# A change to a kernel

A Trainium2 kernel in raw Bass. Each change is traced through the code before it is run; then its result is given, and at the end why.

## The inputs

The reference program's inputs, by name, type and shape:

~~~text
L0_attn_a_x: float32 [16, 512, 128]
L0_attn_a_w_in: float32 [384, 128]
L0_attn_a_b_in: float32 [384]
L0_attn_a_w_out: float32 [128, 128]
L0_attn_a_b_out: float32 [128]
L0_attn_b_Wqkv: float32 [384, 128]
L0_attn_b_Wo: float32 [128, 128]
L0_attn_b_log_xi: float32 [16]
L0_attn_b_pi_gate_logit: float32 [16]
L0_attn_b_e_gate_logit: float32 [16]
L0_ffn_gate_w: float32 [16, 128]
L0_ffn_Wg: float32 [16, 256, 128]
L0_ffn_Wu: float32 [16, 256, 128]
L0_ffn_Wd: float32 [16, 128, 256]
L0_ffn_Ws_g: float32 [256, 128]
L0_ffn_Ws_u: float32 [256, 128]
L0_ffn_Ws_d: float32 [128, 256]
~~~

## The kernel

This version passes the check below. Parts that the changes do not touch are left out, as marked.

~~~python
from contextlib import ExitStack
import math
import numpy as np
import concourse.bass as bass
from concourse import mybir
F32 = mybir.dt.float32
BF16 = mybir.dt.bfloat16
U32 = mybir.dt.uint32
I32 = mybir.dt.int32
ALU = mybir.AluOpType
ACT = mybir.ActivationFunctionType
AX = mybir.AxisListType
P = 128
B, N, D = 16, 512, 128
H, DH = 16, 8
T = N // P
# ... lines 17 to 19 left out
MASKED = -1.0e30
STRIDE_A, SEG_A = 4, 64
SLOT = 64
# ... lines 23 to 29 stand in the diff
        return
    eng.wait_ge(sem, value)
def need_apart(eng, sem, value, least):
    if isinstance(value, int):
        return need(eng, sem, value)
    at = eng.to_reg(value)
    eng.wait_ge(sem, least)
    eng.wait_ge(sem, at)
class Count:
    def __init__(self, sem, per_turn):
        self.sem, self.per_turn = sem, per_turn
    def turn(self, i):
        self.base, self.n = self.per_turn * i, 0
    def add(self, ins):
        ins.then_inc(self.sem, 1)
        self.n += 1
    def wait(self, eng):
        eng.wait_ge(self.sem, self.base + self.n)
    def wait_apart(self, eng):
        need_apart(eng, self.sem, self.base + self.n, self.n)
    def end(self, what):
        assert self.n == self.per_turn, (what, self.n, self.per_turn)
def live(m, count):
    return not isinstance(m, int) or 0 <= m < count
def pipeline(eng, body, count, peel, drain):
    for n in range(peel):
        body(n, n % 2, n // 2)
    with eng.Fori(peel // 2, count // 2) as j:
        body(2 * j, 0, j)
        body(2 * j + 1, 1, j)
    for n in range(count, count + drain):
        body(n, n % 2, n // 2)
def moe_block(nc, tag, src, dst, xn_dram, gate_w, w_exp, w_sh, wd_sh):
# ... lines 63 to 66 left out
    with ExitStack() as ctx:
        def sb(name, shape, dt=F32):
            return ctx.enter_context(nc.sbuf_tensor(f"{tag}_{name}", shape, dt))
        def sem(name):
            return ctx.enter_context(nc.semaphore(f"{tag}_{name}"))
        ps = ctx.enter_context(nc.psum_tensor(f"{tag}_ps", [P, 8, 512], F32))
        ident = sb("ident", [P, P])
# ... lines 74 to 83 left out
        xnT = sb("xnT", [P, 2, N])
# ... lines 85 to 105 left out
        pool_setup = sem("pool_setup")
        vchain = sem("vchain")
# ... lines 108 to 176 left out
        def _(pool):
            nc.gpsimd.memset(ident[:], 0.0).then_inc(pool_setup, 1)
            nc.gpsimd.memset(expo[:], -0.5).then_inc(pool_setup, 1)
            nc.gpsimd.iota(roff_i[:], [[0, 1]], base=0, channel_multiplier=1).then_inc(pool_setup, 1)
            pool.wait_ge(pool_setup, 3)
            nc.gpsimd.affine_select(out=ident[:], in_=ident[:], compare_op=ALU.not_equal, fill=1.0, base=0,
                                    pattern=[[-1, P]], channel_multiplier=1).then_inc(pool_setup, 1)
# ... lines 184 to 210 left out
        def _(act):
            def shared_step(n, s, half):
# ... lines 213 to 216 left out
                nc.scalar.activation(xnT[:, s, :], ps[:, 0, :], ACT.Copy).then_inc(xnT_ready, 1)
                for j in range(FJ):
                    act.wait_ge(gu_done, FJ * n + j + 1)
                    need(act, h_ready, FJ * (n - 1) + j + 1)
                    nc.scalar.activation(gel[:, j, :], ps[:, 2 + 2 * j, :], ACT.Gelu).then_inc(gelu_done, 1)
# ... lines 222 to 224 left out
            def expert_step(n, s, half):
# ... lines 226 to 229 left out
                nc.scalar.activation(xgT[:, s, :].rearrange("p (a c) -> p a c", a=2), ps[:, 0:2, :], ACT.Copy)\
                    .then_inc(xgT_ready, 1)
                for u in range(UNITS):
# ... lines 233 to 235 left out
                    elif n == 0:
                        act.wait_ge(h_ready, FJ * B)
                    nc.scalar.activation(gel[:, u % 2, :], ps[:, 2 + 2 * (u % 2), :], ACT.Gelu).then_inc(e_gelu, 1)
            pipeline(act, expert_step, E, 2, 0)
        @block.tensor
        def _(pe):
            pe.wait_ge(pool_setup, 4)
            pe.wait_ge(consts_loaded, 48)
            def shared_step(n, s, half):
# ... lines 245 to 251 left out
                if live(m, B):
                    pe.wait_ge(h_ready, FJ * (m + 1))
                    need(pe, y_ready, m - 1)
                    for t in range(T):
                        for j in range(FJ):
                            last = nc.tensor.matmul(ps[:, 6 + ms, t * D:(t + 1) * D],
# ... lines 258 to 260 left out
                if live(n, B):
                    pe.wait_ge(xnT_ready, n + 1)
                    need(pe, logits_read, n)
                    for t in range(T):
                        last = nc.tensor.matmul(ps[:, 1, t * E:(t + 1) * E], xnT[:, s, t * P:(t + 1) * P], gw[:],
                                                start=True, stop=True)
                    last.then_inc(logits_done, 1)
                    for j in range(FJ):
                        need(pe, h_ready, FJ * (n - 1) + j + 1)
                        for half_w in range(2):
                            last = nc.tensor.matmul(ps[:, 2 + 2 * j + half_w, :],
                                                    wsh[:, half_w * FE + j * P:half_w * FE + (j + 1) * P],
                                                    xnT[:, s, :], start=True, stop=True)
# ... lines 274 to 276 left out
            for g in range(2):
                for t in range(T):
                    last = nc.tensor.transpose(ps[:, g, t * P:(t + 1) * P], pr[:, g, t, :], ident[:])
            last.then_inc(rows_turned, 1)
            pe.wait_ge(top_ready, 1)
            for g in range(2):
                nc.tensor.transpose(ps[:, 2, g * P:(g + 1) * P],
                                    topd[:, g, :, :].rearrange("p a c -> p (a c)"), ident[:])
                last = nc.tensor.transpose(ps[:, 3, g * P:(g + 1) * P],
                                           posd[:, g, :, :].rearrange("p a c -> p (a c)"), ident[:])
            last.then_inc(top_turned, 1)
            def expert_step(n, s, half):
                if live(n, E):
# ... lines 290 to 293 left out
                    for k in range(PAIRS):
                        last = nc.tensor.transpose(ps[:, k // 4, (k % 4) * P:(k % 4 + 1) * P], xg[:, s, k, :],
                                                   ident[:])
                    last.then_inc(e_turned, 1)
                m, ms = n - 1, 1 - s
                if live(m, E):
                    pe.wait_ge(e_h, UNITS * (m + 1))
                    need(pe, eo_ready, m)
                    for k in range(PAIRS):
                        for j in range(FJ):
                            last = nc.tensor.matmul(ps[:, 6 + k // 4, (k % 4) * D:(k % 4 + 1) * D],
# ... lines 305 to 308 left out
                if live(n, E):
                    pe.wait_ge(xgT_ready, n + 1)
                    pe.wait_ge(w_loaded[s], 16 * (half + 1))
                    for u in range(UNITS):
# ... lines 313 to 315 left out
                        for half_w in range(2):
                            last = nc.tensor.matmul(ps[:, 2 + 2 * (u % 2) + half_w, :],
# ... lines 318 to 322 left out
        def _(dve):
            chain = Count(vchain, 2 * T)
            def shared_step(n, s, half):
                if live(n, B):
                    chain.turn(n)
                    dve.wait_ge(x_loaded, 16 * (n + 1))
                    for t in range(T):
                        chain.add(nc.vector.bn_stats(stats[:, s, t, :], xr[:, bass.ds(n * T + t, 1), :]
                                                     .rearrange("p a d -> p (a d)")))
                    chain.wait_apart(dve)
                    for t in range(T):
                        chain.add(nc.vector.bn_aggr(mv[:, s, t, :], stats[:, s, t, :]))
                    chain.wait(dve)
# ... lines 336 to 345 left out
                    chain.end("normalisation")
                m, ms = n - 1, 1 - s
                if live(m, B):
                    dve.wait_ge(logits_done, m + 1)
                    nc.vector.tensor_copy(lg[:, bass.ds(m * T, T), :],
                                          ps[:, 1, 0:T * E].rearrange("p (t e) -> p t e", e=E))\
                        .then_inc(logits_read, 1)
                    need(dve, down_done, m - 1)
                    for j in range(FJ):
                        dve.wait_ge(gelu_done, FJ * m + j + 1)
                        nc.vector.tensor_tensor(hT[:, ms, j, 0:512], gel[:, j, :], ps[:, 3 + 2 * j, :], ALU.mult)\
                            .then_inc(h_ready, 1)
                m, ms = n - 2, s
                if live(m, B):
# ... lines 360 to 362 left out
                    nc.vector.tensor_tensor(y[:, ms, :, :], ps[:, 6 + ms, :].rearrange("p (t d) -> p t d", d=D),
                                            xr[:, bass.ds(m * T, T), :], ALU.add).then_inc(y_ready, 1)
            pipeline(dve, shared_step, B, 4, 2)
            at = [2 * T * B]
            def link(ins):
                ins.then_inc(vchain, 1)
                at[0] += 1
                dve.wait_ge(vchain, at[0])
# ... lines 371 to 385 left out
            dve.wait_ge(pool_setup, 4)
# ... lines 387 to 391 left out
            link(nc.vector.tensor_copy(rows[:], ps[:, 0:2, :]))
            for r in range(CAP // 8):
                at8 = slice(8 * r, 8 * r + 8)
                for g in range(2):
                    last = nc.vector.max(top[:, g, at8], rows[:, g, :])
                    last.then_inc(vchain, 1)
                    at[0] += 1
                for g in range(2):
                    dve.wait_ge(vchain, at[0] - 1 + g)
                    nc.vector.max_index(pos[:, g, at8], top[:, g, at8], rows[:, g, :]).then_inc(vchain, 1)
                at[0] += 2
                if r < CAP // 8 - 1:
                    for g in range(2):
                        dve.wait_ge(vchain, at[0] - 1 + g)
                        nc.vector.match_replace(rows[:, g, :], top[:, g, at8], rows[:, g, :], -1.0)\
                            .then_inc(vchain, 1)
                    at[0] += 2
                dve.wait_ge(vchain, at[0])
# ... lines 410 to 416 left out
            for g in range(2):
                for a in range(2):
                    rows_a = slice(a * CAP, (a + 1) * CAP)
                    for bank, out in ((2, weight), (3, tok_v)):
                        v = ps[rows_a, bank, g * P:(g + 1) * P].rearrange("p (k a e) -> p a e k", a=2, e=E)
# ... lines 422 to 424 left out
            def expert_step(n, s, half):
                m, ms = n - 1, 1 - s
                if live(m, E):
# ... lines 428 to 430 left out
                    for c in range(2):
                        last = nc.vector.tensor_tensor(
                            eo[:, ms, 4 * c:4 * c + 4, :], ps[:, 6 + c, :].rearrange("p (k d) -> p k d", d=D),
# ... lines 434 to 436 left out
                if live(n, E):
                    need(dve, e_down, n - 1)
                    for u in range(UNITS):
                        a, j = u // FJ, u % FJ
                        dve.wait_ge(e_gelu, UNITS * n + u + 1)
                        nc.vector.tensor_tensor(hT[:, s, j, a * 512:(a + 1) * 512], gel[:, u % 2, :],
                                                ps[:, 3 + 2 * (u % 2), :], ALU.mult).then_inc(e_h, 1)
            pipeline(dve, expert_step, E, 4, 2)
class Step:
    def __init__(self, i, odd, now, before, filled0, read0, first_slot, least=None):
        self.i, self.odd, self.now, self.before = i, odd, now, before
        self.filled0, self.read0, self.first_slot = filled0, read0, first_slot
        self.least = least or self
        self.uses = [u for u in now if u[1]]
        self.uses_before = [u for u in before if u[1]]
        self.at = {label: k for k, (label, _) in enumerate(self.uses)}
    def slot(self, label):
        return (self.first_slot + self.at[label]) % 3
    def filled(self, label):
        return self.filled0 + self.at[label] + 1
    def read(self, label):
        k = self.at[label]
        reader = self.uses[k][1]
        return reader, self.read0[reader] + sum(r == reader for _, r in self.uses[:k + 1])
    def read_before(self, label):
        k = [u[0] for u in self.uses_before].index(label)
        reader = self.uses_before[k][1]
        return reader, self.read0[reader] - sum(r == reader for _, r in self.uses_before[k + 1:])
    def freed(self, label):
        k = self.at[label] - 3
        if k >= 0:
            return self.read(self.uses[k][0])
        if len(self.uses_before) + k >= 0:
            return self.read_before(self.uses_before[k][0])
        return None
def attention_block(nc, tag, src, dst, turns, w_qkv, w_o, causal_tiles, bias=None, gates=None, keep=None):
# ... lines 473 to 478 stand in the diff
    for half in range(2):
        for t in range(T):
            n_keys = P * len(seen(t))
            pitch = {128: 128, 256: 256}.get(n_keys, 512)
# ... lines 483 to 485 left out
    for s in range(SETS):
        heads = range(4 * s, 4 * s + 4)
        if whole:
# ... lines 489 to 493 left out
    where = {(h, k): (g, col) for g, parts in enumerate(exp_groups) for h, k, col in parts}
    NG, NM = len(exp_groups), len(max_groups)
    GS = NG // SETS
    RING = 2 * GS
    max_half, exp_half = NM // 2, NG // 2
    split_at, turn_at = (9, 14) if whole else (4, 7)
    LEAD = 3
    def events(i):
        x, m, e, f = (0 <= i + d < turns for d in (2, 1, 0, -1))
        out = []
        def add(stage, *named):
            if stage:
# ... lines 506 to 534 stand in the diff
        return out
    loop_pairs = max(0, (turns - 4) // 2)
    def counts(i):
        uses = [r for _, r in events(i) if r]
        return {"filled": len(uses), **{r: uses.count(r) for r in ("act", "dve")}}
    def step_of(i):
        before = [counts(j) for j in range(-2, i)]
        total = {key: sum(c[key] for c in before) for key in ("filled", "act", "dve")}
        return Step(i, i % 2, events(i), events(i - 1), total["filled"], total, total["filled"] % 3)
    def step_in_loop(n, odd):
        least, full = step_of(2 + odd), counts(2)
        ahead = {key: least.read0[key] + 2 * full[key] * (n - 1) for key in full}
        assert 2 * full["filled"] % 3 == 0
        return Step(2 * n + odd, odd, least.now, least.before, ahead["filled"], ahead, least.first_slot, least)
    def run(eng, work):
# ... lines 550 to 552 left out
        if loop_pairs:
            with eng.Fori(1, 1 + loop_pairs) as n:
# ... lines 555 to 558 left out
    with ExitStack() as ctx:
        def sb(name, shape, dt=F32):
            return ctx.enter_context(nc.sbuf_tensor(f"{tag}_{name}", shape, dt))
        def sem(name):
            return ctx.enter_context(nc.semaphore(f"{tag}_{name}"))
# ... lines 564 to 570 stand in the diff
        wo = sb("wo", [P, D])
        xr = sb("xr", [P, turns * T, D])
        stats = sb("stats", [P, T, 6])
# ... lines 574 to 578 left out
        xnT = sb("xnT", [P, T * P])
        qkv = sb("qkv", [P, 2, T, 3 * D])
        rest = sb("rest", [P, 2, T, D])
        stk = sb("stk", [P, 2, 2, T * H, SLOT], BF16)
# ... lines 583 to 592 stand in the diff
        y = sb("y", [P, T, D])
        consts_loaded = sem("consts_loaded")
        pool_setup = sem("pool_setup")
# ... lines 596 to 599 left out
        vchain = sem("vchain")
# ... lines 601 to 605 left out
        psum_filled = sem("psum_filled")
        psum_read = {"act": sem("psum_read_by_scalar"), "dve": sem("psum_read_by_vector")}
        v_copied = sem("v_copied")
# ... lines 609 to 615 stand in the diff
        y_free = sem("y_free")
        kept = sem("kept")
        y_stored = sem("y_stored")
        if whole:
            lin = sb("lin", [P, 3, H])
            gts = sb("gts", [P, 3, H])
            pos_i = sb("pos_i", [P, T], I32)
            posf = sb("posf", [P, T])
            freq = sb("freq", [P, DH // 2])
            th0 = sb("th0", [P, T, DH // 2])
            th = sb("th", [P, T, H, DH // 2])
            turnsf = sb("turnsf", [P, T * H * DH // 2])
            ang = sb("ang", [P, T * H * DH // 2])
            cs = sb("cs", [P, 2, T, 2, H * DH // 2])
            rot = sb("rot", [P, T, 2 * D])
            tmp = sb("tmp", [P, 4, T, D])
            dec = sb("dec", [P, T * H])
            decr = sb("decr", [P, 2, T * H])
        else:
            brow = sb("brow", [1, 4 * D])
            ones1 = sb("ones1", [1, P])
# ... lines 637 to 651 stand in the diff
                sp.dma_start(xr[:, bass.ds(j * T, T), :], src(j)).then_inc(x_loaded, 16)
            load(0)
            sp.dma_start(wqkv[:], w_qkv).then_inc(consts_loaded, 16)
            sp.dma_start(wo[:], w_o).then_inc(consts_loaded, 16)
            if whole:
                for c in range(3):
                    sp.dma_start(lin[:, c, :], gates[c].unsqueeze(0).to_broadcast([P, H]))\
# ... lines 659 to 664 left out
            def work(step):
                i = step.i
                for label, _ in step.now:
# ... lines 668 to 671 left out
                    elif label == "proj":
                        wait_read(sp, step, "proj")
# ... lines 674 to 679 left out
        @block.gpsimd
        def _(pool):
            nc.gpsimd.memset(expo[:], -0.5).then_inc(pool_setup, 1)
# ... lines 683 to 690 stand in the diff
            nc.gpsimd.affine_select(out=mask_q[:], in_=mask_q[:], compare_op=ALU.is_ge, fill=MASKED, base=0,
# ... lines 692 to 705 stand in the diff
                    value = float(np.float32(math.pi) ** np.float32(1.0 - 2 * f / DH))
# ... lines 707 to 715 stand in the diff
                i, j, odd = step.i, step.i + 2, step.odd
                labels = [label for label, _ in step.now]
                if "aggregate" in labels:
# ... lines 719 to 729 stand in the diff
                        pool.wait_ge(setup_done, 1)
                    chain.turn(j)
                    wait_read(pool, step, "qkv1")
                    even, one = (qkv[:, odd, :, bass.ds(o, D, step=2)] for o in range(2))
                    cos, sin = (cs[:, c, :, :, :].rearrange("p t a x -> p t (a x)") for c in range(2))
                    for c, (a, b) in enumerate(((even, cos), (one, sin), (even, sin), (one, cos))):
                        chain.add(nc.gpsimd.tensor_tensor(tmp[:, c, :, :], a, b, ALU.mult))
                    chain.wait(pool)
                    need(pool, split_done, j)
                    nc.gpsimd.tensor_tensor(rot[:, :, bass.ds(0, D, step=2)], tmp[:, 0, :, :], tmp[:, 1, :, :],
                                            ALU.subtract)
# ... lines 741 to 753 stand in the diff
            if whole:
                act.wait_ge(consts_loaded, 80)
                nc.scalar.activation(gts[:, :, :], lin[:, :, :], ACT.Exp, scale=-1.0).then_inc(setup_act, 1)
                for c in range(2):
                    act.wait_ge(setup_chain, ANGLE_STEPS[c])
                    nc.scalar.activation(cs[:, c, :, 0, :], ang[:].rearrange("p (t x) -> p t x", t=T), ACT.Sin)
                    nc.scalar.activation(cs[:, c, :, 1, :], ang[:].rearrange("p (t x) -> p t x", t=T), ACT.Sin)\
                        .then_inc(setup_act, 1)
# ... lines 762 to 772 stand in the diff
                    act.wait_ge(psum_filled, step.filled(label))
                    if label[:3] == "exp":
                        g = int(label[3:])
                        if g % GS == 0:
                            need(act, pv_done, SETS * i + g // GS - 1)
                        nc.scalar.activation(pT[:, g % RING, :], here, ACT.Exp, scale=SCALE)\
                            .then_inc(psum_read["act"], 1)
                    elif label[:3] == "qkv":
                        c = int(label[3:])
                        if c == 0:
                            need(act, v_copied, i + 1)
                            need(act, split_done, i + 1)
                        nc.scalar.activation(qkv[:, odd, 2 * c:2 * c + 2, :],
                                             here.rearrange("p (a x) -> p a x", a=2)[:, :, 0:3 * D],
                                             ACT.Copy).then_inc(psum_read["act"], 1)
                    elif label == "oT":
                        nc.scalar.activation(oT[:], here[:, 0:T * P], ACT.Copy).then_inc(psum_read["act"], 1)
                    else:
                        out, turn = {"k0": (kT, odd), "k1": (kT, 1 - odd), "r0": (qT, odd), "r1": (qT, odd)}[label]
                        c = int(label[1])
                        nc.scalar.activation(out[:, turn, 4 * c:4 * c + 4, :],
                                             here.bitcast(BF16).rearrange("p (a x) -> p a x", a=4),
                                             ACT.Copy).then_inc(psum_read["act"], 1)
            run(act, work)
        @block.tensor
        def _(pe):
            pe.wait_ge(pool_setup, POOL_SETUP[whole])
            pe.wait_ge(consts_loaded, 80 if whole else 48)
# ... lines 801 to 839 stand in the diff
                            for t in range(T):
                                at = ((pair % 4) * T + t) * P
                                last = nc.tensor.transpose(
                                    out.bitcast(BF16)[:, at:at + P],
# ... lines 844 to 855 stand in the diff
                            nc.tensor.matmul(out[:, col:col + n_keys], side(qT, 1 - odd, h, ROWS1, t * P, P),
                                             side(kT, 1 - odd, h, ROWS1, seen(t)[0] * P, n_keys),
                                             start=True, stop=False)
                            diag = col + n_keys - P
# ... lines 860 to 869 stand in the diff
                                             side(qT, odd, h, ROWS2, k * P, n_q), start=True, stop=False)
                            last = nc.tensor.matmul(out[:, col:col + P], identb[:], mask_k[:], start=False, stop=True)
                    elif kind == "xnT":
                        need_apart(pe, xn_ready, i + 3, least + 3)
# ... lines 874 to 881 stand in the diff
                            last = nc.tensor.matmul(part, xnT[:, t * P:(t + 1) * P], wqkv[:], start=True, stop=whole)
# ... lines 883 to 901 stand in the diff
                            if not whole:
                                last = nc.tensor.matmul(part, ones1[:], brow[0:1, 3 * D:4 * D],
# ... lines 904 to 907 left out
        def _(dve):
            if whole:
                at = [0]
                def link(ins):
                    ins.then_inc(setup_chain, 1)
                    at[0] += 1
                    dve.wait_ge(setup_chain, at[0])
# ... lines 915 to 917 left out
                dve.wait_ge(pool_setup, POOL_SETUP[whole])
                link(nc.vector.tensor_copy(posf[:], pos_i[:]))
                link(nc.vector.tensor_tensor(gts[:, 0, :], gts[:, 0, :], gts[:, 2, :], ALU.mult))
                dec_v = dec[:].rearrange("p (t h) -> p t h", h=H)
                link(nc.vector.tensor_tensor(dec_v, posf[:].unsqueeze(2).to_broadcast([P, T, H]),
                                             gts[:, 0:1, :].to_broadcast([P, T, H]), ALU.mult))
                link(nc.vector.tensor_scalar(dec[:], dec[:], 1.0 / SCALE, None, ALU.mult))
                k_dec = [[stk[:, turn, 1, :, DECAY_AT + c] for c in range(3)] for turn in range(2)]
# ... lines 926 to 931 left out
                link(nc.vector.tensor_tensor(th0[:, :, :], posf[:].unsqueeze(2).to_broadcast([P, T, DH // 2]),
                                             freq[:].unsqueeze(1).to_broadcast([P, T, DH // 2]), ALU.mult))
                for t in range(T):
                    link(nc.vector.tensor_tensor(th[:, t, :, :], th0[:, t:t + 1, :].to_broadcast([P, H, DH // 2]),
                                                 gts[:, 1, :].unsqueeze(2).to_broadcast([P, H, DH // 2]), ALU.mult))
# ... lines 937 to 939 left out
                for c, quarter in enumerate((0.25, 0.0)):
# ... lines 941 to 949 left out
                    assert at[0] == ANGLE_STEPS[c], at
                dve.wait_ge(setup_act, 3)
# ... lines 952 to 958 stand in the diff
                source = rot if whole else qkv[:, step.odd, :, :]
                def part(c, n):
                    return stk[:, step.odd, c, :, n * DH:(n + 1) * DH].rearrange("p (t h) e -> p t h e", h=H)
                def whole_value(c):
                    return source[:, :, c * D:(c + 1) * D].rearrange("p t (h e) -> p t h e", e=DH)
                def left(c):
                    return rest[:, c, :, :].rearrange("p t (h e) -> p t h e", e=DH)
                if c_step == 0:
                    if whole:
                        dve.wait_ge(rotated, step.i + 3)
                    else:
                        wait_read(dve, step, "qkv1")
                    if "r1" in step.at:
                        dve.wait_ge(psum_filled, step.filled("r1"))
                    for c in range(2):
                        chain.add(nc.vector.tensor_copy(part(c, 0), whole_value(c)))
                elif c_step == 1:
                    chain.wait(dve)
                    for c in range(2):
                        chain.add(nc.vector.tensor_tensor(left(c), whole_value(c), part(c, 0), ALU.subtract))
                elif c_step == 2:
                    chain.wait(dve)
                    for c in range(2):
                        chain.add(nc.vector.tensor_copy(part(c, 4), left(c)))
                else:
                    chain.wait(dve)
# ... lines 985 to 991 stand in the diff
                    return xr[:, bass.ds(j * T + t, 1), :].rearrange("p a d -> p (a d)")
                for label, reader in step.now:
                    if label == "stats":
                        chain.turn(j)
                        dve.wait_ge(x_loaded, 16 * (j + 1))
# ... lines 997 to 1003 stand in the diff
                        nc.vector.tensor_scalar(ve[:], mv[:, :, 1], EPS, None, ALU.add).then_inc(var_ready, 1)
                    elif label == "xn":
                        dve.wait_ge(rstd_ready, j + 1)
                        for t in range(T):
                            last = nc.vector.tensor_scalar(xn[:, t, :], tile(t), mv[:, t, 0:1], rstd[:, t:t + 1],
                                                           ALU.subtract, ALU.mult)
# ... lines 1010 to 1015 stand in the diff
                        wait_read(dve, step, f"max{NM - 1}")
                        neg_chain.add(nc.vector.tensor_scalar(mrest[:, 0, :], mx[:], -1.0, None, ALU.mult))
# ... lines 1018 to 1026 left out
                        neg_chain.end("maximum")
                    if reader != "dve":
# ... lines 1029 to 1031 left out
                    if label[:3] == "max":
                        t, h0, heads, n_keys, pitch = max_groups[int(label[3:])]
                        nc.vector.tensor_reduce(
                            mx[:, t * H + h0:t * H + h0 + heads].rearrange("p (x a) -> p a x", a=2),
                            here.rearrange("p (a x k) -> p a x k", a=2, k=pitch)[:, :, :, 0:n_keys],
                            AX.X, ALU.max).then_inc(psum_read["dve"], 1)
                    elif label == "xnT":
                        nc.vector.tensor_copy(xnT[:], here[:, 0:T * P]).then_inc(psum_read["dve"], 1)
                    elif label in ("q0", "q1"):
                        c, turn = (0, odd) if label == "q0" else (1, 1 - odd)
                        nc.vector.tensor_copy(qT[:, turn, 4 * c:4 * c + 4, :],
                                              here.bitcast(BF16).rearrange("p (a x) -> p a x", a=4))\
                            .then_inc(psum_read["dve"], 1)
                    elif label == "sums":
                        sums = here.rearrange("p (a x) -> p a x", a=2)[:, :, 0:T // 2 * H * (DH + 1)]\
                            .rearrange("p a (x e) -> p a x e", e=DH + 1)
                        sum_chain.turn(i - 1)
                        sum_chain.add(nc.vector.reciprocal(osum[:, :, :], sums[:, :, :, DH]))
                        sum_chain.wait(dve)
                        nc.vector.tensor_tensor(on[:, :, :].rearrange("p (a t) (h e) -> p a (t h) e", a=2, e=DH),
                                                sums[:, :, :, 0:DH],
                                                osum[:, :, :].unsqueeze(3).to_broadcast([P, 2, T // 2 * H, DH]),
                                                ALU.mult).then_inc(psum_read["dve"], 1)
                    elif label == "proj":
                        dve.wait_ge(y_free, i)
                        nc.vector.tensor_tensor(y[:, :, :], here[:, 0:T * D].rearrange("p (t d) -> p t d", d=D),
                                                xr[:, bass.ds((i - 1) * T, T), :], ALU.add)\
                            .then_inc(psum_read["dve"], 1)
# ... lines 1060 to 1099 left out
~~~

## The check

Each version is built for the chip and then run in the instruction-level simulator with its race detector on. The run must end, and the outputs must be finite and agree with the reference within bounds. A version can fail by a data race, a semaphore race, a deadlock, NaN or inf, wrong values, a read of memory that it has not written, or a refusal by the build. The simulator fills memory that was never written with NaN and refuses most reads of bytes that still belong to an earlier tile. The race detector takes semaphore waits and drains, with what follows from them, as order. Queue order serves between TensorE's matmuls and transposes, except in the row-tile case below; on another engine it does not order a compute instruction's write after an earlier compute instruction's read, whatever the distance. It also counts as data races, when nothing orders them, two engines on one PSUM bank and 32-partition quadrant, reads included; two matmuls from different row tiles of one tiling mode into one bank and quadrant; and two Pool instructions in which different Q7 cores both read or both write the same 16 partitions, the cores being counted from each operand's start partition. A wait on an engine's compute instruction covers its earlier compute instructions. Most reads of SBUF or PSUM bytes last written under another tensor's name are refused, padding included.

## Change 1, to the kernel above

~~~diff
--- before.py
+++ after.py
@@ -23,7 +23,7 @@
 DECAY_AT, MAX_AT = 6 * DH, 6 * DH + 3
 ROWS1, ROWS2 = MAX_AT, MAX_AT + 3
 ANGLE_STEPS = (25, 32)
-POOL_SETUP = {True: 21, False: 19}
+POOL_SETUP = {True: 26, False: 24}
 SCALE = 1.0 / math.sqrt(DH)
 def need(eng, sem, value):
     if isinstance(value, int) and value <= 0:
@@ -473,6 +473,8 @@
     whole = causal_tiles
     SETS = H // 4
     WIDE = P // 4
+    BANKS = ((0, 1, 2), (3,))
+    bank_of = {s: b for b, sets in enumerate(BANKS) for s in sets}
     seen = (lambda t: range(t + 1)) if whole else (lambda t: range(t, t + 1))
     askers = (lambda k: range(k, T)) if whole else (lambda k: range(k, k + 1))
     max_groups = []
@@ -506,29 +508,36 @@
                 out.extend(named)
         def max_group(g):
             add(m and g < NM, (f"max{g}", "dve"))
-        add(m, ("k1", "act"), ("q1", "dve"))
         max_group(0)
         add(x, ("stats", None))
+        add(f, ("pv30", None), ("ot0", None))
         max_group(1)
         add(x, ("aggregate", None))
-        add(e, ("r0", "act"), ("r1", "act"))
-        add(f, ("pv3", None))
+        add(f, ("pv31", None))
+        add(e, ("r0", "act"))
+        add(f, ("pv32", None))
         max_group(2)
         add(x, ("xn", None))
+        add(f, ("pv33", None))
         for g in range(NG):
             add(e, (f"exp{g}", "act"))
             max_group(g + LEAD)
-            add(f and g == 0, ("ot3", None))
+            add(f and g == 0, ("ot1", None))
+            add(m and g == 1, ("k1", "act"))
+            add(m and g == (2 if whole else 1), ("q1", "dve"))
+            add(e and g == (4 if whole else 1), ("r1", "act"))
             add(f and g == 1, ("sums", "dve"))
             add(x and g == 1, ("xnT", "dve"))
             add(f and g == 3, ("oT", "act"))
-            add(x and g == 2, ("qkv0", "act"), ("qkv1", "act"))
+            add(x and g == 2, ("qkv0", "act"))
+            add(x and g == 3, ("qkv1", "act"))
             add(f and g == 4, ("proj", "dve"))
             for s in range(SETS - 1):
-                add(e and g == GS * (s + 1) + 1, (f"pv{s}", None))
-                add(e and g == min(GS * (s + 1) + 3, NG - 1), (f"ot{s}", None))
+                for k in range(T):
+                    add(e and g == GS * (s + 1) + 1 + (k if whole else 0), (f"pv{s}{k}", None))
             for c in range(4):
                 add(x and g == min(split_at + c, NG - 1), (f"split{c}", None))
+            add(x and g == min(split_at + 4, NG - 1), ("stack", None))
             add(x and g == turn_at, ("k0", "act"))
             add(x and g == min(turn_at + 1, NG - 1), ("q0", "dve"))
         add(m, ("negative_max", None))
@@ -564,7 +573,7 @@
         ps = ctx.enter_context(nc.psum_tensor(f"{tag}_ps", [P, 8, 512], F32))
         ident = sb("ident", [P, P])
         identb = sb("identb", [P, P], BF16)
-        select = sb("select", [P, 4, DH + 1])
+        select = sb("select", [P, 3, 4, DH + 1])
         mask_q = sb("mask_q", [P, P], BF16)
         mask_k = sb("mask_k", [P, P], BF16)
         wqkv = sb("wqkv", [P, 3 * D])
@@ -583,10 +592,11 @@
         qT = sb("qT", [P, 2, H // 2, T * P], BF16)
         kT = sb("kT", [P, 2, H // 2, T * P], BF16)
         v1 = sb("v1", [P, T, H, WIDE])
+        v1_sets = [(4 * s, (DH + 1) * (s % 3)) for s in range(SETS)]
         mx = sb("mx", [P, T * H])
         mrest = sb("mrest", [P, 2, T * H])
         pT = sb("pT", [P, RING, 1024])
-        ot = sb("ot", [P, SETS, T * P])
+        ot = sb("ot", [P, 2, T * P])
         osum = sb("osum", [P, 2, T * H // 2])
         on = sb("on", [P, T, D])
         oT = sb("oT", [P, T * P])
@@ -609,7 +619,7 @@
         pool_chain = sem("pool_chain")
         rotated = sem("rotated")
         split_done = sem("split_done")
-        stack_ready = sem("stack_ready")
+        stack_ready = {"act": sem("q_stack_ready"), "dve": sem("k_stack_ready")}
         neg_max_ready = sem("neg_max_ready")
         pv_done = sem("pv_done")
         ot_copied = sem("ot_copied")
@@ -637,15 +647,9 @@
         block = ctx.enter_context(nc.Block())
         def slot(k):
             return ps[:, 2 * k:2 * k + 2, :].rearrange("p a c -> p (a c)")
-        def wait_for(eng, found, least, apart):
-            if found is None:
-                return
-            if apart:
-                need_apart(eng, psum_read[found[0]], found[1], least[1])
-            else:
-                eng.wait_ge(psum_read[found[0]], found[1])
-        def wait_read(eng, step, label, apart=False):
-            wait_for(eng, step.read(label), step.least.read(label), apart)
+        def wait_read(eng, step, label):
+            reader, count = step.read(label)
+            eng.wait_ge(psum_read[reader], count)
         @block.sync
         def _(sp):
             def load(j):
@@ -683,8 +687,9 @@
             nc.gpsimd.memset(ident[:], 0.0).then_inc(pool_setup, 1)
             nc.gpsimd.memset(mask_q[:], 0.0).then_inc(pool_setup, 1)
             nc.gpsimd.memset(mask_k[:], 0.0).then_inc(pool_setup, 1)
+            nc.gpsimd.memset(stk[:, :, :, :, MAX_AT:SLOT].rearrange("p a b n s -> p (a b n) s"), 0.0)\
+                .then_inc(pool_setup, 1)
             nc.gpsimd.memset(v1[:], 0.0).then_inc(pool_setup, 1)
-            nc.gpsimd.memset(stk[:], 0.0).then_inc(pool_setup, 1)
             pool.wait_ge(pool_setup, 6)
             nc.gpsimd.affine_select(out=ident[:], in_=ident[:], compare_op=ALU.not_equal, fill=1.0, base=0,
                                     pattern=[[-1, P]], channel_multiplier=1).then_inc(pool_setup, 1)
@@ -692,14 +697,18 @@
                                     pattern=[[-1, P]], channel_multiplier=1).then_inc(pool_setup, 1)
             nc.gpsimd.affine_select(out=mask_k[:], in_=mask_k[:], compare_op=ALU.is_ge, fill=MASKED, base=0,
                                     pattern=[[1, P]], channel_multiplier=-1).then_inc(pool_setup, 1)
-            nc.gpsimd.memset(v1[:, :, :, DH:DH + 1], 1.0).then_inc(pool_setup, 1)
+            for h, c in v1_sets:
+                nc.gpsimd.memset(v1[:, :, h:h + 4, c + DH:c + DH + 1], 1.0).then_inc(pool_setup, 1)
             for turn in range(2):
                 nc.gpsimd.memset(stk[:, turn, 0, :, DECAY_AT:DECAY_AT + 3], 1.0).then_inc(pool_setup, 1)
                 nc.gpsimd.memset(stk[:, turn, 1, :, MAX_AT:MAX_AT + 3], 1.0).then_inc(pool_setup, 1)
-            pool.wait_ge(pool_setup, 14)
+            pool.wait_ge(pool_setup, 17)
             nc.gpsimd.tensor_copy(identb[:], ident[:]).then_inc(pool_setup, 1)
-            nc.gpsimd.tensor_copy(select[:], ident[:].rearrange("p (j c) -> p j c", c=WIDE)[:, :, 0:DH + 1])\
-                .then_inc(pool_setup, 1)
+            for n in range(3):
+                c = (DH + 1) * n
+                nc.gpsimd.tensor_copy(select[:, n, :, :],
+                                      ident[:].rearrange("p (j c) -> p j c", c=WIDE)[:, :, c:c + DH + 1])\
+                    .then_inc(pool_setup, 1)
             if whole:
                 nc.gpsimd.iota(pos_i[:], [[P, T]], base=0, channel_multiplier=1).then_inc(pool_setup, 1)
                 for f in range(DH // 2):
@@ -707,9 +716,9 @@
                     nc.gpsimd.memset(freq[:, f:f + 1], value).then_inc(pool_setup, 1)
             else:
                 nc.gpsimd.memset(ones1[:], 1.0).then_inc(pool_setup, 1)
-                pool.wait_ge(pool_setup, 17)
+                pool.wait_ge(pool_setup, 22)
                 nc.gpsimd.memset(mask_q[SEG_A:P, 0:SEG_A], MASKED).then_inc(pool_setup, 1)
-                pool.wait_ge(pool_setup, 18)
+                pool.wait_ge(pool_setup, 23)
                 nc.gpsimd.memset(mask_k[0:SEG_A, SEG_A:P], MASKED).then_inc(pool_setup, 1)
             chain = Count(pool_chain, 4)
             def work(step):
@@ -719,11 +728,12 @@
                     pool.wait_ge(var_ready, j + 1)
                     nc.gpsimd.tensor_tensor(rstd[:], ve[:], expo[:], ALU.pow).then_inc(rstd_ready, 1)
                 if "exp0" in labels:
-                    if "pv3" in labels:
+                    if "pv33" in labels:
                         need_apart(pool, pv_done, SETS * i, SETS * step.least.i)
-                    for t in range(T):
-                        last = nc.gpsimd.tensor_copy(v1[:, t, :, 0:DH],
-                                                     qkv[:, odd, t, 2 * D:3 * D].rearrange("p (h e) -> p h e", e=DH))
+                    for h, c in v1_sets:
+                        last = nc.gpsimd.tensor_copy(v1[:, :, h:h + 4, c:c + DH],
+                                                     qkv[:, odd, :, 2 * D + h * DH:2 * D + (h + 4) * DH]
+                                                     .rearrange("p t (h e) -> p t h e", e=DH))
                     last.then_inc(v_copied, 1)
                 if "qkv1" in labels and whole:
                     if isinstance(i, int) and i == -2:
@@ -741,13 +751,6 @@
                     nc.gpsimd.tensor_tensor(rot[:, :, bass.ds(1, D, step=2)], tmp[:, 2, :, :], tmp[:, 3, :, :],
                                             ALU.add).then_inc(rotated, 1)
                     chain.end("rotation")
-                if "split3" in labels:
-                    need_apart(pool, split_done, j + 1, step.least.i + 3)
-                    for c, copies in ((1, ((0, 3), (0, 5), (4, 1))), (0, ((0, 1), (0, 2), (4, 3)))):
-                        for a, b in copies:
-                            last = nc.gpsimd.tensor_copy(stk[:, odd, c, :, b * DH:(b + 1) * DH],
-                                                         stk[:, odd, c, :, a * DH:(a + 1) * DH])
-                    last.then_inc(stack_ready, 1)
             run(pool, work)
         @block.scalar
         def _(act):
@@ -762,11 +765,16 @@
             def work(step):
                 i, odd = step.i, step.odd
                 for label, reader in step.now:
+                    if label == "stack":
+                        act.wait_ge(split_done, i + 3)
+                        for a, b in ((0, 1), (0, 2), (4, 3)):
+                            last = nc.scalar.activation(stk[:, odd, 0, :, b * DH:(b + 1) * DH],
+                                                        stk[:, odd, 0, :, a * DH:(a + 1) * DH], ACT.Copy)
+                        last.then_inc(stack_ready["act"], 1)
                     if label[:2] == "ot":
-                        s = int(label[2:])
-                        done = SETS * i + s + 1 if s < SETS - 1 else SETS * i
-                        act.wait_ge(pv_done, done)
-                        nc.scalar.activation(ot[:, s, :], ps[:, 6 + s % 2, :], ACT.Copy).then_inc(ot_copied, 1)
+                        b = int(label[2:])
+                        act.wait_ge(pv_done, SETS * (i - 1) + BANKS[b][-1] + 1)
+                        nc.scalar.activation(ot[:, b, :], ps[:, 6 + b, :], ACT.Copy).then_inc(ot_copied, 1)
                     if reader != "act":
                         continue
                     here = slot(step.slot(label))
@@ -801,39 +809,54 @@
             def side(x, turn, h, rows, c0, n):
                 r0 = SLOT * (h % 2)
                 return x[r0:r0 + rows, turn, h // 2, c0:c0 + n]
+            def wait_reads(step, *uses):
+                for reader in psum_read:
+                    found = [(use(step.least)[1], use) for use in uses
+                             if use(step.least) is not None and use(step.least)[0] == reader]
+                    if found:
+                        count, use = max(found, key=lambda x: x[0])
+                        need_apart(pe, psum_read[reader], use(step)[1], count)
             def work(step):
                 i, odd, least = step.i, step.odd, step.least.i
                 for label, reader in step.now:
                     if label[:2] == "pv":
-                        s = int(label[2:])
-                        if s < SETS - 1:
-                            done, ahead = SETS * i + s, SETS * least + s
-                            wait_read(pe, step, f"exp{GS * (s + 1) - 1}", True)
+                        s, k = int(label[2]), int(label[3])
+                        if k > 0:
+                            pass
+                        elif s < SETS - 1:
+                            wait_reads(step, lambda x: x.read(f"exp{GS * (s + 1) - 1}"))
                         else:
-                            done, ahead = SETS * i - 1, SETS * least - 1
-                            wait_for(pe, step.read_before(f"exp{NG - 1}"),
-                                     step.least.read_before(f"exp{NG - 1}"), True)
-                        if s == 0:
+                            wait_reads(step, lambda x: x.read_before(f"exp{NG - 1}"))
+                        if s == 0 and k == 0:
                             need_apart(pe, v_copied, i + 1, least + 1)
-                        need_apart(pe, ot_copied, done - 1, ahead - 1)
-                        for k in range(T):
-                            for h in range(4 * s, 4 * s + 4):
-                                g, col = where[h, k]
-                                n_q, row = len(askers(k)) * P, WIDE * (h % 4)
-                                last = nc.tensor.matmul(ps[row:row + WIDE, 6 + s % 2, k * P:k * P + n_q],
-                                                        v1[:, k, h, :], pT[:, g % RING, col:col + n_q],
-                                                        start=(k == 0 or not whole), stop=(k == T - 1 or not whole),
-                                                        tile_position=(0, row))
-                        last.then_inc(pv_done, 1)
+                            need_apart(pe, ot_copied, 2 * i, 2 * least)
+                        b = bank_of[s]
+                        for h in range(4 * s, 4 * s + 4):
+                            g, col = where[h, k]
+                            n_q, row = len(askers(k)) * P, WIDE * (h % 4)
+                            last = nc.tensor.matmul(ps[row:row + WIDE, 6 + b, k * P:k * P + n_q],
+                                                    v1[:, k, h, :], pT[:, g % RING, col:col + n_q],
+                                                    start=(s == BANKS[b][0] and (k == 0 or not whole)),
+                                                    stop=(s == BANKS[b][-1] and (k == T - 1 or not whole)),
+                                                    tile_position=(0, row))
+                        if k == T - 1:
+                            last.then_inc(pv_done, 1)
                     if not reader:
                         continue
                     out = slot(step.slot(label))
-                    wait_for(pe, step.freed(label), step.least.freed(label), True)
+                    needed = {"max0": [lambda x: x.read_before("k0"), lambda x: x.read_before("q0")],
+                              f"max{max_half}": [lambda x: x.read("k1"), lambda x: x.read("q1")],
+                              "exp0": [lambda x: x.read("r0")], f"exp{exp_half}": [lambda x: x.read("r1")],
+                              "qkv0": [lambda x: x.read("xnT")], "oT": [lambda x: x.read("sums")],
+                              "proj": [lambda x: x.read("oT")]}.get(label, [])
+                    wait_reads(step, lambda x: x.freed(label), *needed)
                     kind, number = label.rstrip("0123456789"), int("0" + label.lstrip("abcdefghijklmnopqrstuvwxyzTN"))
                     if kind in ("k", "q", "r"):
                         turn = 1 - odd if label in ("k1", "q1") else odd
                         if label == "k0":
-                            need_apart(pe, stack_ready, i + 3, least + 3)
+                            need_apart(pe, stack_ready["dve"], i + 3, least + 3)
+                        if label == "q0":
+                            need_apart(pe, stack_ready["act"], i + 3, least + 3)
                         if label == "r0":
                             need_apart(pe, neg_max_ready, i + 1, least + 1)
                         for pair in range(4 * number, 4 * number + 4):
@@ -844,12 +867,6 @@
                                     stk[:, turn, int(kind == "k"), t * H + 2 * pair:t * H + 2 * pair + 2, :]
                                     .rearrange("p a s -> p (a s)"), identb[:])
                     elif kind == "max":
-                        if number == 0:
-                            for needed in ("k0", "q0"):
-                                wait_for(pe, step.read_before(needed), step.least.read_before(needed), True)
-                        if number == max_half:
-                            wait_read(pe, step, "k1", True)
-                            wait_read(pe, step, "q1", True)
                         t, h0, heads, n_keys, pitch = max_groups[number]
                         for h in range(h0, h0 + heads):
                             col = 512 * (h % 2) + pitch * ((h - h0) // 2)
@@ -860,10 +877,6 @@
                             last = nc.tensor.matmul(out[:, diag:diag + P], identb[:], mask_q[:],
                                                     start=False, stop=True)
                     elif kind == "exp":
-                        if number == 0:
-                            wait_read(pe, step, "r0", True)
-                        if number == exp_half:
-                            wait_read(pe, step, "r1", True)
                         for h, k, col in exp_groups[number]:
                             n_q = len(askers(k)) * P
                             nc.tensor.matmul(out[:, col:col + n_q], side(kT, odd, h, ROWS2, k * P, P),
@@ -874,8 +887,6 @@
                         for t in range(T):
                             last = nc.tensor.transpose(out[:, t * P:(t + 1) * P], xn[:, t, :], ident[:])
                     elif kind == "qkv":
-                        if number == 0:
-                            wait_read(pe, step, "xnT", True)
                         for a in range(2):
                             t = 2 * number + a
                             part = out[:, 512 * a:512 * a + 3 * D]
@@ -883,19 +894,18 @@
                             if not whole:
                                 last = nc.tensor.matmul(part, ones1[:], brow[0:1, 0:3 * D], start=False, stop=True)
                     elif kind == "sums":
-                        need_apart(pe, ot_copied, SETS * i, SETS * least)
-                        for s in range(SETS):
+                        need_apart(pe, ot_copied, 2 * i, 2 * least)
+                        for b, sets in enumerate(BANKS):
                             for t in range(T):
-                                at = 512 * (t // 2) + ((t % 2) * H + 4 * s) * (DH + 1)
-                                last = nc.tensor.matmul(out[:, at:at + 4 * (DH + 1)], ot[:, s, t * P:(t + 1) * P],
-                                                        select[:].rearrange("p j e -> p (j e)"),
-                                                        start=True, stop=True)
+                                at = 512 * (t // 2) + ((t % 2) * H + 4 * sets[0]) * (DH + 1)
+                                last = nc.tensor.matmul(out[:, at:at + 4 * len(sets) * (DH + 1)],
+                                                        ot[:, b, t * P:(t + 1) * P],
+                                                        select[:, 0:len(sets), :, :]
+                                                        .rearrange("p s j e -> p (s j e)"), start=True, stop=True)
                     elif kind == "oT":
-                        wait_read(pe, step, "sums", True)
                         for t in range(T):
                             last = nc.tensor.transpose(out[:, t * P:(t + 1) * P], on[:, t, :], ident[:])
                     elif kind == "proj":
-                        wait_read(pe, step, "oT", True)
                         for t in range(T):
                             part = out[:, t * D:(t + 1) * D]
                             last = nc.tensor.matmul(part, oT[:, t * P:(t + 1) * P], wo[:], start=True, stop=whole)
@@ -952,7 +962,8 @@
                 nc.vector.tensor_copy(decr[:, 1, 0:1], decr[:, 0, 0:1]).then_inc(setup_done, 1)
             else:
                 dve.wait_ge(pool_setup, POOL_SETUP[whole])
-            chain = Count(vchain, 2 * T + 6)
+            PARTS_CHAIN = 2 * T + 6
+            chain = Count(vchain, PARTS_CHAIN)
             neg_chain = Count(max_chain, 4)
             sum_chain = Count(sums_chain, 1)
             def parts_step(step, c_step):
@@ -985,7 +996,6 @@
                     for c, n in ((0, 5), (1, 2)):
                         last = nc.vector.tensor_tensor(part(c, n), left(c), part(c, 4), ALU.subtract)
                     last.then_inc(split_done, 1)
-                    chain.end("norm and parts")
             def work(step):
                 i, j, odd = step.i, step.i + 2, step.odd
                 def tile(t):
@@ -997,7 +1007,7 @@
                         for t in range(T):
                             chain.add(nc.vector.bn_stats(stats[:, t, :], tile(t)))
                     elif label == "aggregate":
-                        need_apart(dve, vchain, chain.base + chain.n, (2 * T + 6) * (step.least.i + 2) + chain.n)
+                        need_apart(dve, vchain, chain.base + chain.n, PARTS_CHAIN * (step.least.i + 2) + chain.n)
                         for t in range(T):
                             chain.add(nc.vector.bn_aggr(mv[:, t, :], stats[:, t, :]))
                         chain.wait(dve)
@@ -1010,6 +1020,13 @@
                         last.then_inc(xn_ready, 1)
                     elif label[:5] == "split":
                         parts_step(step, int(label[5:]))
+                    elif label == "stack":
+                        dve.wait_ge(split_done, j + 1)
+                        for a, b in ((0, 3), (0, 5), (4, 1)):
+                            last = nc.vector.tensor_copy(stk[:, odd, 1, :, b * DH:(b + 1) * DH],
+                                                         stk[:, odd, 1, :, a * DH:(a + 1) * DH])
+                        last.then_inc(stack_ready["dve"], 1)
+                        chain.end("norm and parts")
                     elif label == "negative_max":
                         q_max = [stk[:, 1 - odd, 0, :, MAX_AT + c] for c in range(3)]
                         neg_chain.turn(i + 1)
~~~

### Trace

1. Hunks in order.
 - `POOL_SETUP` becomes 26/24.
 - `BANKS`/`bank_of` put sets 0, 1 and 2 in PSUM bank 6 and set 3 in bank 7.
 - `events` moves k1, q1 and r1 into the exp loop, splits pv by k, renames the ot labels and adds `stack`.
 - `select` becomes [P,3,4,9] and `ot` becomes two banks wide. `v1_sets` offsets are 0, 9, 18, 0.
 - `stack_ready` is split in two, and `wait_for` is removed.
 - Pool setup: the stk memset shrinks, and the ones, `select` and v copies go per set. Pool's stack copies leave.
 - ACT gains the q stack copies and the two-bank `ot`.
 - PE gains `wait_reads`, the new `start` flags and the wider sums matmul.
 - DVE gains the k stack copies, and `chain.end` moves.

2. `POOL_SETUP`. The first memsets are expo, ident, mask_q, mask_k, stk and v1, which gives 6. Three affine_selects give 9, four ones memsets 13, and four stk ones 17, matching `pool.wait_ge(pool_setup, 17)`. identb gives 18 and three selects 21. Whole adds one iota and four freq memsets, giving 26. Otherwise ones1 is 22 and the two mask memsets are 23 and 24. The counts close.

3. The stk memset. Is every byte that `memset(stk[:], 0.0)` used to cover still written before it is read? `MAX_AT = 6*8+3 = 51` and `DECAY_AT = 48`, so the new memset covers columns 51..63.
 - Columns 0..47 are six parts of 8: parts 0, 4 and 5/2 from `parts_step`, the rest from the stack copies. For c=0 these write 0, 4, 5, then 1, 2, 3. For c=1 they write 0, 4, 2, then 3, 5, 1. Both sides are complete.
 - Columns 48..50 on side 0 get `stk[:, turn, 0, :, DECAY_AT:DECAY_AT + 3], 1.0`.
 - On side 1 the ones go to `MAX_AT:MAX_AT + 3`, which is 51..53, not 48..50.
 - The only name for side 1, columns 48..50, is `k_dec = [[stk[:, turn, 1, :, DECAY_AT + c] ...` under `if whole:`. `dec` and `decr` are allocated only for whole. The DVE's other branch is just `dve.wait_ge(pool_setup, POOL_SETUP[whole])`, followed at once by `PARTS_CHAIN`. Pool's other branch writes ones1 and the masks.

 With `whole` false, nothing printed writes those three columns for any head.

4. Who reads them? The k0 transpose takes `stk[:, turn, int(kind == "k"), t*H + 2*pair : ... + 2, :]`, all 64 columns of two heads. It runs at turn i = -2, the first turn (`x` is `0 <= i+2`). It waits only on `stack_ready["dve"]` and its slot. `ROWS1 = MAX_AT = 51`, so rows 48..50 also enter the max product against the q ones. This is a read of unwritten bytes. If another block held that address before, the bytes stand under another name, since the tensors are named by `tag`. The calls are in left-out lines, so which block runs first is unseen.

5. Event order, `whole` false. Does k1 still come before the max group that needs it? `n_keys = 128`, so `pitch` is 128. The reduce views the slot as a=2, x=4, k=128, and its output `(x a)` forces 8 heads per group. Two halves times four tiles give NM = 8 and `max_half = 4`. Max0..2 come first; g=0 adds max3; g=1 runs `max_group(g + LEAD)`, which is max4, and only then `add(m and g == 1, ("k1", "act"))` and q1. PE's `needed` for `max4` holds `x.read("k1")` and `x.read("q1")`, and both transposes stand later in PE's own queue. PE would wait for ever. This is first met at turn -1, after the k0 read of step 4.

6. The same order with `whole` true: per half the groups number 1+2+4+4 = 11, so NM = 22 and max11 comes at g=8, after k1 (g=1) and q1 (g=2). The exp groups are 5 per set, so exp10 follows r1 at g=4. That path holds.

7. PV flags. Whole: in bank 6, s=0, k=0 starts each head's own 32-row quadrant over 512 columns; everything later there accumulates, and v1's foreign columns are zero, so the sets add on disjoint rows. Not whole: `start=(s == BANKS[b][0] and (k == 0 or not whole))` is true for set 0 at k = 0, 1, 2 and 3. The Trainium skill, on PSUM, says a first matmul clears the written bits of the whole 2 KiB bank on its quadrants. After k=3 only columns 384..511 keep their bits. Set 1 at k=0 then finds clear bits and overwrites set 0's rows with zeros. The denominator there becomes 0, so `reciprocal` gives inf and 0 times inf gives NaN. This is a third fault of the same path, met later still.

8. `ot` handshake. ot0 at turn i waits `pv_done` 4(i-1)+3 and ot1 waits 4i. pv00 and sums wait `ot_copied` 2i, which is two copies per turn for turns 1..i. Reuse of `ot`: ACT's later oT wait on `psum_filled` covers the sums matmuls. It closes.

9. Stack copies. ACT waits `split_done` i+3 and DVE waits j+1 = i+3, the same number. Old readers of stk: r1 precedes split, and split0 waits `psum_filled` for r1. The copies read parts 0 and 4 and write others, so none overlaps its input. q0 waits the ACT semaphore and k0 the DVE one. Sound.

10. Operands. The sums matmul writes at most 108 columns: at = 144 + 0 with 108, then 144 + 108 with 36, up to 288 inside a bank. The `select` slice merges 3×4×9 contiguously. Pool copies stay in SBUF. ACT's bf16 copies are SBUF to SBUF. All legal. `ot` shrinks by 4 KiB, and `select` grows by 288 bytes.

11. Weighing. Three faults sit on the path with `causal_tiles` false: unwritten k columns 48..50 read by the very first k0 (turn -2), a PE self-wait at max4 (turn -1), and cleared written-bits in bank 6. The first is met on every schedule, before the other two. The forecast is a failure by a read of memory never written, with the hang next if that read were to slip through as plain NaN.

Verdict before the run: it reads memory that it has not written, or goes out of bounds (chance of passing: 3 in 100).

### Result

The version produced NaN or inf.

~~~text
NonfiniteError: a_ps has 12288 nan elements, 4.6875%
~~~

## Trying a fix

Steps 3 and 4 found it: 12288 is rows 48..50 and 112..114 times 2048 bf16 columns of k0's slot in `a_ps`, 4.6875% of 128 by 2048. The memset must start at `DECAY_AT`. Steps 5 and 7 hold too, so event order and written-bit flags need repair.

~~~diff
--- before.py
+++ after.py
@@ -524,6 +524,6 @@
             max_group(g + LEAD)
             add(f and g == 0, ("ot1", None))
-            add(m and g == 1, ("k1", "act"))
-            add(m and g == (2 if whole else 1), ("q1", "dve"))
+            add(m and g == (1 if whole else 0), ("k1", "act"))
+            add(m and g == (2 if whole else 0), ("q1", "dve"))
             add(e and g == (4 if whole else 1), ("r1", "act"))
             add(f and g == 1, ("sums", "dve"))
@@ -688,5 +688,5 @@
             nc.gpsimd.memset(mask_q[:], 0.0).then_inc(pool_setup, 1)
             nc.gpsimd.memset(mask_k[:], 0.0).then_inc(pool_setup, 1)
-            nc.gpsimd.memset(stk[:, :, :, :, MAX_AT:SLOT].rearrange("p a b n s -> p (a b n) s"), 0.0)\
+            nc.gpsimd.memset(stk[:, :, :, :, DECAY_AT:SLOT].rearrange("p a b n s -> p (a b n) s"), 0.0)\
                 .then_inc(pool_setup, 1)
             nc.gpsimd.memset(v1[:], 0.0).then_inc(pool_setup, 1)
@@ -837,6 +837,6 @@
                             last = nc.tensor.matmul(ps[row:row + WIDE, 6 + b, k * P:k * P + n_q],
                                                     v1[:, k, h, :], pT[:, g % RING, col:col + n_q],
-                                                    start=(s == BANKS[b][0] and (k == 0 or not whole)),
-                                                    stop=(s == BANKS[b][-1] and (k == T - 1 or not whole)),
+                                                    start=(s == BANKS[b][0] and k == 0),
+                                                    stop=(s == BANKS[b][-1] and k == T - 1),
                                                     tile_position=(0, row))
                         if k == T - 1:
~~~

Columns 48..50 of side 1 become zero without a new instruction, so the setup counts stay. k1 and q1 now precede max4 at g=1. One start per bank and quadrant lets later columns overwrite clear bits and later sets accumulate. The sequence changes slots but not the number of uses. The remaining risk is a race or a count behind left-out lines that the early NaN hid; it looks moderate. Chance of passing: 80 in 100.

The patched version passed the check.

The pass confirms that the patched version, which was not run on a chip, is clean of the NaN. It does not prove the order hunk or the `start`/`stop` hunk, which no run tested alone. The patch cures the fault. It gives up part of the smaller memset, three columns per head, and k1 and q1 one exp group later when `whole` is false. "The memset must start at `DECAY_AT`" is too strong: a separate memset of side 1's columns under Pool's `else`, with the counts raised, would do.

## Why change 1 failed

The rule, from the check, is that the simulator fills never-written memory with NaN. In the first kernel `nc.gpsimd.memset(stk[:], 0.0)` protected these bytes.

A chip would be harmed (not run): side 0 holds ones in these columns, and `ROWS1` and `ROWS2` both include them, so leftover SBUF contents would be added to every score that is computed before the self-wait of step 5.

The trace in hindsight. Steps 3 and 4 found the unwritten columns and their first reader. The message names the product of that read, NaN in PSUM, so the kind of failure given in step 11 and the verdict, a refused read of unwritten memory, was not the kind reported.

Step 11 is false in "with the hang next if that read were to slip through as plain NaN": the read did come through as NaN, and the run was reported for that, not for a hang.

The result settles step 4's doubt about another block's old bytes: NaN fits memory never written, in the block tagged `a`.

The self-wait of step 5 and the cleared bits of step 7 follow from the printed code, but the failing run ended before either. The patched version has neither, so its pass shows no more than that their repairs do no harm in the check. Step 5's group sizes lean on the left-out construction of `max_groups`.

To carry over. When a setup memset is narrowed because later writes cover the rest, list, for every column taken out of it, the write that comes before the column's first read, for each side and each value of a build flag. Here the only name printed for side 1's columns 48..50 stood under `if whole:`, and the lines that write through it are left out.
